# A change to a kernel

A Trainium2 kernel in raw Bass. Each change is traced through the code before it is run; then its result is given, and at the end why.

## The inputs

From the reference program:

~~~python
kernel_name = 'mk_recurrent_d2_jaxref_r8_8caf19'
~~~

The reference program's inputs, by name, type and shape:

~~~text
L0_attn_x: float32 [16, 256, 128]
L0_attn_W_w: float32 [384, 128]
L0_attn_W_b: float32 [384]
L0_attn_proj_w: float32 [128, 128]
L0_attn_proj_b: float32 [128]
L0_attn_ln_g: float32 [128]
L0_attn_ln_b: float32 [128]
L0_attn_rpb: float32 [511, 16]
L0_ffn_gate_W: float32 [128, 8]
L0_ffn_gate_b: float32 [8]
L0_ffn_W1: float32 [8, 128, 512]
L0_ffn_b1: float32 [8, 512]
L0_ffn_W2: float32 [8, 512, 128]
L0_ffn_b2: float32 [8, 128]
L1_attn_W_Q: float32 [128, 128]
L1_attn_W_K: float32 [128, 128]
L1_attn_W_V: float32 [128, 128]
L1_ffn_Wr: float32 [128, 8]
L1_ffn_rb: float32 [8]
L1_ffn_W1: float32 [8, 128, 256]
L1_ffn_W2: float32 [8, 256, 128]
L1_ffn_W3: float32 [8, 128, 256]
L1_ffn_Ws1: float32 [128, 256]
L1_ffn_Ws2: float32 [256, 128]
L1_ffn_Ws3: float32 [128, 256]
~~~

## The kernel

This version passes the check below. Parts that the changes do not touch are left out, as marked.

~~~python
from contextlib import ExitStack
import numpy as np
import concourse.bass as bass
from concourse import mybir
F32 = mybir.dt.float32
BF16 = mybir.dt.bfloat16
I32 = mybir.dt.int32
ALU = mybir.AluOpType
ACT = mybir.ActivationFunctionType
X = mybir.AxisListType.X
P = 128
B, S = 16, 256
NT = B * S // P
GT = 4
NG = NT // GT
H, HD = 16, 8
E = 8
F0 = 512
F1 = 256
SLOTS = 256
SHARED = B * S // SLOTS
ROUTED0 = (B * S + E * (SLOTS - 1)) // SLOTS
ROUTED1 = (2 * B * S + E * (SLOTS - 1)) // SLOTS
# ... lines 24 to 26 left out
XROW = P + 16
WCOLS1 = 6 * P
FIRST = 13
TOPS = 4
OF_DVE1 = tuple(range(6, B))
GATES = (0, 3, 1, 4, 2, 5, 6, 7)
LN_EPS = 1e-5
BIG = 1e30
# ... lines 35 to 41 stand in the diff
class Sems:
    before = None
    def __init__(self, nc, _):
        self.nc, self.stack, self.all = nc, ExitStack(), []
        self.old, Sems.before = Sems.before, self
    def __call__(self, name):
        self.all.append(self.stack.enter_context(self.nc.semaphore(name)))
        return self.all[-1]
# ... lines 50 to 57 left out
class Bias:
    def __init__(self, nc, ctx):
        self.q = ctx.enter_context(nc.sbuf_tensor("bias_q", [P, H, S], F32))
def build_constants(nc, R, D, bias):
    with ExitStack() as ctx:
# ... lines 63 to 66 left out
        bias_in, stats_ok, mv_ok = sem("c_bias_in"), sem("c_stats_ok"), sem("c_mv_ok")
        eps_ok, rstd_ok = sem("c_eps_ok"), sem("c_rstd_ok")
# ... lines 69 to 72 left out
        loads = [(R.gate_w[0][:], D["gate_W"]), (R.gate_w[1][:], D["Wr"]),
                 (R.gb[:], bass.AP(tensor=D["gate_b"].tensor, offset=0, ap=[[0, P], [1, E]])),
                 (R.rb[:], bass.AP(tensor=D["rb"].tensor, offset=0, ap=[[0, P], [1, E]])),
                 (R.w_qkv[:], D["w_qkv"]), (R.b_qk[:], D["b_qk"]),
                 (R.b_v[:], D["b_v"]), (R.w_proj[:], D["w_proj"]),
                 (R.b_proj[:], bass.AP(tensor=D["b_proj"].tensor, offset=0, ap=[[0, P], [1, P]])),
                 (R.ln_g[:], bass.AP(tensor=D["ln_g"].tensor, offset=0, ap=[[0, P], [1, P]])),
                 (R.ln_b[:], bass.AP(tensor=D["ln_b"].tensor, offset=0, ap=[[0, P], [1, P]])),
                 (R.w_x1[:], D["w_x1"])]
        @block.sync
        def _(sp):
# ... lines 84 to 87 left out
            sp.dma_start(bias.q[:], D["rpb_rows"]).then_inc(bias_in, 16)
# ... lines 89 to 91 left out
        def _(pool):
            pool.memset(R.blank[:], 0.0).then_inc(flags, 1)
            pool.memset(R.xn[:, :, P:XROW], 0.0).then_inc(flags, 1)
# ... lines 95 to 117 left out
        def _(dve):
            dve.memset(R.zero32[:], 0.0)
            dve.wait_ge(x_in, 16)
            with dve.Fori(0, NG) as g:
                for k in range(GT):
                    dve.bn_stats(stats[:, bass.ds(GT * g + k, 1), :], R.x[:, GT * g + k, :]).then_inc(stats_ok, 1)
            dve.wait_ge(stats_ok, NT)
            for t in range(NT):
                dve.bn_aggr(R.mean_var[:, t, :], stats[:, t, :]).then_inc(mv_ok, 1)
            dve.wait_ge(loaded, 16 * len(loads))
            dve.tensor_copy(bv_wide[:], R.b_v[:].to_broadcast([P, P])).then_inc(bv_wide_ok, 1)
# ... lines 129 to 134 left out
def wait_if(eng, sem, value):
    if not isinstance(value, int) or value > 0:
        eng.wait_ge(sem, value)
# ... lines 138 to 141 left out
def row_rstd(pool, R, mv_ok, eps_ok, rstd_ok):
    pool.wait_ge(mv_ok, NT)
    pool.tensor_tensor(R.var_eps[:], R.mean_var[:, :, 1], R.eps[:].to_broadcast([P, NT]), ALU.add).then_inc(eps_ok, 1)
    pool.wait_ge(eps_ok, 1)
    pool.tensor_tensor(R.rstd[:], R.var_eps[:], R.neg_half[:].to_broadcast([P, NT]), ALU.pow).then_inc(rstd_ok, 1)
def layer_norm_gate(nc, R, D, bias):
    tag = "n0_"
    with ExitStack() as ctx:
        sem = Sems(nc, ctx)
        ctx.callback(sem.done)
        def sb(name, shape, dt=F32):
            return ctx.enter_context(nc.sbuf_tensor(tag + name, shape, dt))
        xn = [sb(f"xn{u}", [P, GT, P]) for u in range(2)]
        xt = [sb(f"xt{u}", [P, GT * P]) for u in range(2)]
# ... lines 156 to 158 left out
        turned, xt_ok = sem.pair(tag + "turned"), sem.pair(tag + "xt_ok")
# ... lines 160 to 164 left out
        def _(sp):
            sem.clear_old(sp)
            def pair(sp, j):
                for u in range(2):
# ... lines 169 to 172 left out
                    sp.dma_start(R.xt[:, bass.ds(GT * P * g, GT * P)], xt[u][:]).then_inc(xt_kept[u], 16)
# ... lines 174 to 178 left out
        def _(dve):
            def centre(dve, j):
                for u in range(2):
                    wait_if(dve, turned[u], j)
                    wait_if(dve, xn_kept[u], 16 * j)
                    for k in range(GT):
                        t = GT * (2 * j + u) + k
                        dve.tensor_scalar(xn[u][:, k, :], R.x[:, t, :], R.mean_var[:, t, 0:1],
                                          R.rstd[:, bass.ds(t, 1)], ALU.subtract, ALU.mult).then_inc(xn_ok[u], 1)
# ... lines 188 to 212 left out
        def _(pe):
            def turn(pe, j):
                for u in range(2):
# ... lines 216 to 219 left out
                    mm.then_inc(turned[u], 1)
# ... lines 221 to 233 left out
        def _(act):
            def pair(act, j):
                for u in range(2):
                    wait_if(act, turned[u], j + 1)
                    wait_if(act, gated[u], j)
                    wait_if(act, xt_kept[u], 16 * j)
                    act.activation(xt[u][:], pt[u][:], ACT.Copy).then_inc(xt_ok[u], 1)
            pairs_of_groups(act, pair)
def route(nc, R, D, layer, f):
# ... lines 243 to 245 left out
    with ExitStack() as ctx:
        sem = Sems(nc, ctx)
        ctx.callback(sem.done)
        def sb(name, shape, dt=F32):
            return ctx.enter_context(nc.sbuf_tensor(tag + name, shape, dt))
# ... lines 251 to 258 left out
        tiles, last, start = sb("tiles", [P, E]), sb("last", [P, E]), sb("start", [P, E])
        before = sb("before", [P, ROUTED1, E])
# ... lines 261 to 265 left out
        zeroed = sem(tag + "zeroed")
        if layer == 1:
# ... lines 268 to 272 left out
            down_ok, y_ok = sem(tag + "down_ok"), sem(tag + "y_ok")
# ... lines 274 to 325 left out
        def _(sp):
            sem.clear_old(sp)
            if layer == 0:
                sp.wait_ge(zeroed, blank_slots(sp, R, D["slots0"], ROUTED0, zeroed))
        @block.gpsimd
        def _(pool):
# ... lines 332 to 336 left out
            else:
                for i in range(SHARED0):
# ... lines 339 to 341 left out
                    pool.tensor_tensor(hid[u][:], lin[u][:], pre[u][:], ALU.mult).then_inc(hid_ok, 1)
        @block.scalar
        def _(act):
            def read_up(i):
# ... lines 346 to 349 left out
                act.activation(lin[u][:], ph[u][0][:], ACT.Copy).then_inc(read_ok, 1)
            def read_y(i):
                act.wait_ge(down_ok, i + 1)
                act.activation(f.shared[:, 2 * i:2 * i + 2, :], py[i % 2][:, 0:2 * P].rearrange("p (k d) -> p k d", k=2),
                               ACT.Copy).then_inc(y_ok, 1)
# ... lines 355 to 361 left out
        def _(pe):
# ... lines 363 to 369 left out
            def down(i):
                u = i % 2
                wait_if(pe, y_ok, i - 1)
                pe.wait_ge(hid_ok, i + 1)
                for k in range(2):
                    for c in range(2):
                        at = c * SLOTS + k * P
# ... lines 377 to 394 left out
def blank_slots(eng, R, slots, tiles, done):
    n = 4
    for i in range(0, tiles, n):
        m = (min(i + n, tiles) - i) * SLOTS // P
        eng.dma_start(slots[i * SLOTS:i * SLOTS + m * P, 0:P].rearrange("(n p) d -> p n d", p=P),
                      R.blank[:].unsqueeze(1).to_broadcast([P, m, P])).then_inc(done, 16)
    return 16 * -(-tiles // n)
# ... lines 402 to 405 left out
def experts0(nc, R, D):
    tag = "e0_"
    tiles, ahead, C = ROUTED0, AHEAD[0], F0 // P
    with ExitStack() as ctx:
        sem = Sems(nc, ctx)
        ctx.callback(sem.done)
        def sb(name, shape, n=2, dt=F32):
            return [ctx.enter_context(nc.sbuf_tensor(f"{tag}{name}{u}", shape, dt)) for u in range(n)]
# ... lines 414 to 424 left out
        py = [ctx.enter_context(nc.psum_tensor(f"{tag}py{u}", [P, 512], F32)) for u in range(2)]
        in_ok = [sem(f"{tag}in_ok{r}") for r in range(ahead)]
        stored = [sem(f"{tag}stored{r}") for r in range(ahead)]
        turned, x_ok, up_ok, pre_ok = sem(tag + "turned"), sem(tag + "x_ok"), sem(tag + "up_ok"), sem(tag + "pre_ok")
        hid_ok, down_ok, y_ok = sem(tag + "hid_ok"), sem(tag + "down_ok"), sem(tag + "y_ok")
# ... lines 430 to 432 left out
        def over_tiles(eng, do, until=rounds, begin=0):
            at = begin
            if begin == 0:
                for r in range(ahead):
                    do(eng, 0, r)
                at = 1
# ... lines 439 to 449 left out
        def load(sp, j, r):
# ... lines 451 to 456 left out
            sp.dma_start(b_down[r][:], D["b2"][bass.ds(e, 1), :].to_broadcast([P, P])).then_inc(in_ok[r], 16)
        @block.sync
        def _(sp):
# ... lines 460 to 463 left out
            def tile(sp, j, r):
                i = ahead * j + r
                sp.wait_ge(y_ok, i + 1)
# ... lines 467 to 473 left out
        def turn(pe, j, r):
# ... lines 475 to 479 left out
            mm.then_inc(turned, 1)
# ... lines 481 to 490 left out
        def down(pe, j, r):
            i, u = ahead * j + r, r % 2
            wait_if(pe, y_ok, i - 1)
# ... lines 494 to 511 left out
        def x_copy(act, j, r):
            j, r, i = ring(j, r)
            act.wait_ge(turned, i + 1)
            wait_if(act, up_ok, 2 * (i - 1))
            act.activation(x_t[r % 2][:], pt[:, 0:SLOTS], ACT.Copy).then_inc(x_ok, 1)
# ... lines 517 to 535 left out
        def vector_up(dve, j, r):
# ... lines 537 to 539 left out
            for n in range(2):
                dve.wait_ge(up_ok, 2 * i + n + 1)
                wait_if(dve, hid_ok, 2 * (i - 1))
                dve.tensor_tensor(pre[u][:, 2 * n:2 * n + 2, :], ph[u][n][:],
                                  w[r][:, b_up + 2 * n:b_up + 2 * n + 2].unsqueeze(2).to_broadcast([P, 2, SLOTS]),
                                  ALU.add).then_inc(pre_ok, 1)
        def vector_down(dve, j, r):
# ... lines 547 to 550 left out
            dve.tensor_tensor(y_out[r][:], got, b_down[r][:].unsqueeze(1).to_broadcast([P, 2, P]), ALU.add
                              ).then_inc(y_ok, 1)
# ... lines 553 to 560 left out
def combine0(nc, R, D, f):
# ... lines 562 to 564 left out
    with ExitStack() as ctx:
# ... lines 566 to 568 left out
        def sb(name):
            return [ctx.enter_context(nc.sbuf_tensor(f"{tag}{name}{r}", [P, P], F32)) for r in range(ring)]
# ... lines 571 to 575 left out
        stats_ok, mv_ok = sem(tag + "stats_ok"), sem(tag + "mv_ok")
        eps_ok, rstd_ok = sem(tag + "eps_ok"), sem(tag + "rstd_ok")
        xn_ok, turned, xt_ok = sem(tag + "xn_ok"), sem(tag + "turned"), sem(tag + "xt_ok")
# ... lines 579 to 581 left out
        def _(pool):
            def inverse_std(o):
                tiles = slice(octet * o, octet * (o + 1))
                pool.wait_ge(mv_ok, octet * (o + 1))
                pool.tensor_tensor(R.var_eps[:, tiles], R.mean_var[:, tiles, 1], R.eps[:].to_broadcast([P, octet]),
                                   ALU.add).then_inc(eps_ok, 1)
                pool.wait_ge(eps_ok, o + 1)
                pool.tensor_tensor(R.rstd[:, tiles], R.var_eps[:, tiles], R.neg_half[:].to_broadcast([P, octet]),
                                   ALU.pow).then_inc(rstd_ok, 1)
# ... lines 591 to 608 left out
        def _(act):
            def copy_xt(g):
                act.wait_ge(turned, g + 1)
                act.activation(R.xt[:, GT * P * g:GT * P * (g + 1)], pt[g % 2][:], ACT.Copy).then_inc(xt_ok, 1)
# ... lines 613 to 625 left out
        def _(pe):
            def turn(g):
# ... lines 628 to 632 left out
                mm.then_inc(turned, 1)
            def router(g):
# ... lines 635 to 637 left out
                for k in range(GT):
                    t = GT * g + k
                    mm = pe.matmul(pg[g % 2][:, k * E:(k + 1) * E], R.xt[:, t * P:(t + 1) * P], R.gate_w[1][:],
# ... lines 641 to 648 left out
        def _(dve):
            def add(t):
# ... lines 651 to 654 left out
                dve.tensor_tensor(prod[r][:], R.s[:, t, :], gate[r][:], ALU.mult).then_inc(prod_ok, 1)
# ... lines 656 to 658 left out
                dve.tensor_tensor(R.x[:, t, :], R.x[:, t, :], prod[r][:], ALU.add).then_inc(x_ok, 1)
                if t:
                    aggregate(t - 1)
            def statistics(t):
                dve.wait_ge(x_ok, t + 1)
                dve.bn_stats(stats[:, t, :], R.x[:, t, :]).then_inc(stats_ok, 1)
            def aggregate(t):
                dve.wait_ge(stats_ok, t + 1)
                dve.bn_aggr(R.mean_var[:, t, :], stats[:, t, :]).then_inc(mv_ok, 1)
            def centre(t):
                dve.wait_ge(rstd_ok, t // octet + 1)
                dve.tensor_scalar(R.xn[:, t, 0:P], R.x[:, t, :], R.mean_var[:, t, 0:1], R.rstd[:, t:t + 1],
                                  ALU.subtract, ALU.mult).then_inc(xn_ok, 1)
            def logits(g):
                dve.wait_ge(gated, g + 1)
                dve.tensor_scalar(R.logits[:, GT * g:GT * (g + 1), :],
                                  pg[g % 2][:, 0:GT * E].rearrange("p (k e) -> p k e", e=E), SCALE1, None, ALU.mult
                                  ).then_inc(logits_ok, 1)
            for t in range(NT + behind):
                if t < NT:
                    add(t)
                if t == NT - 1:
                    statistics(t)
                    aggregate(t)
                if t >= behind:
                    centre(t - behind)
                    if (t - behind) % GT == GT - 1 and t - behind >= 2 * GT:
                        logits((t - behind) // GT - 2)
            logits(NG - 2)
# ... lines 688 to 695 stand in the diff
        def sb(name, shape, dt=F32):
            return ctx.enter_context(nc.sbuf_tensor(tag + name, shape, dt))
        def ps(name):
            return ctx.enter_context(nc.psum_tensor(tag + name, [P, 512], F32))
        part = [sb(f"part{u}", [P, PARTS, 2 * S], BF16) for u in range(2)]
        qst = [sb(f"qst{u}", [KROWS, H, S], BF16) for u in range(2)]
        kst = [sb(f"kst{u}", [KROWS, H, S], BF16) for u in range(2)]
        va = [sb(f"va{u}", [P, 2, 2, 2, QUAD, 32]) for u in range(2)]
        low = [sb(f"low{r}", [P, QUAD, P]) for r in range(args)]
        high = [sb(f"high{r}", [P, QUAD, S]) for r in range(args)]
        top = [sb(f"top{r}", [P, 2, QUAD]) for r in range(args)]
        prob = [[sb(f"prob{u}{x}", [P, S + P]) for x in range(QUAD)] for u in range(2)]
        o_raw, o_n, o_t = sb("o_raw", [P, 2, S]), sb("o_n", [P, 2, P]), sb("o_t", [P, S])
        rden = sb("rden", [P, 2 * H])
# ... lines 710 to 723 stand in the diff
        y = p_misc[:, S:2 * S].rearrange("p (t d) -> p t d", t=2)
        def at_parts(b, k, f):
            return ((b % 2 * 2 + k) * 2 + f) * PARTS * P // 2 * S
        def spill(sp, b):
            u = b % 2
            sp.wait_ge(s["part3"], b + 1)
            for f in range(2):
                wait_if(sp, stacked[u][f], 64 * (b // 2))
# ... lines 732 to 736 left out
        def stack(sp, b, f):
            u = b % 2
            wait_if(sp, s["scored"], H * (b - 2) + HALF * (f + 1))
            sp.wait_ge(spilled[u][f], 32 * (b // 2 + 1))
            heads = slice(HALF * f, HALF * (f + 1))
            src = bass.AP(tensor=D["parts"].tensor, offset=at_parts(b, 1, f),
                          ap=[[0, PARTS], [HALF * S, PARTS * HD], [1, HALF * S]])
            sp.dma_start(kst[u][:, heads, :], src).then_inc(stacked[u][f], 16)
            for i in range(PARTS):
                src = bass.AP(tensor=D["parts"].tensor, offset=at_parts(b, 0, f) + i * P // 2 * S,
# ... lines 747 to 752 stand in the diff
            for b in range(B):
# ... lines 754 to 775 stand in the diff
            b, h = m // quads, QUAD * (m % quads) + x
# ... lines 777 to 797 stand in the diff
            pe.transpose(bank[:, S:S + P], high[r][:, x, P:S], R.ident[:]).then_inc(s["turned"], 1)
# ... lines 799 to 806 stand in the diff
                    pe.wait_ge(s["ones_ok"], 4)
                wait_if(pe, s["o_raw_ok"], b)
            def early(x, start, stop):
                return pe.matmul(p_o[32 * x:32 * (x + 1), S * i2:S * (i2 + 1)], va[b % 2][:, 0, i1, i2, x, :],
                                 prob[m % 2][x][:, 0:S], start=start, stop=stop)
            def late(x):
                return pe.matmul(p_o[32 * x:32 * (x + 1), S * i2 + P:S * (i2 + 1)], va[b % 2][:, 1, i1, i2, x, :],
                                 prob[m % 2][x][:, S:S + P], start=False, stop=False)
            if i1 == 0:
                for x in range(QUAD):
                    early(x, True, False)
            for x in range(QUAD):
                mm = late(x)
            if i1 == 1:
                for x in range(QUAD):
                    mm = early(x, False, True)
# ... lines 823 to 829 stand in the diff
                    mm = pe.transpose(p_misc[:, at:at + P], o_raw[:, i2, q * P:(q + 1) * P], R.ident[:])
            mm.then_inc(s["o_turned"], 1)
        def turn_on(pe, b):
            pe.wait_ge(s["on_ok"], b + 1)
            for q in range(2):
                mm = pe.transpose(p_misc[:, q * P:(q + 1) * P], o_n[:, q, :], R.ident[:])
            mm.then_inc(s["on_turned"], 1)
        def project_o(pe, b):
            pe.wait_ge(s["o_t_ok"], b + 1)
            for q in range(2):
                mm = pe.matmul(p_misc[:, S + q * P:S + (q + 1) * P], o_t[:, q * P:(q + 1) * P], R.w_proj[:],
                               start=True, stop=True)
            mm.then_inc(s["projected"], 1)
        @block.tensor
        def _(pe):
            for b in range(3):
                project(pe, b)
                if b == 0:
                    values(pe, 0)
            for m in range(2):
                for x in range(QUAD):
                    score(pe, m, x)
            for n in range(last + 8):
                b, g = divmod(n, quads)
                for x in range(QUAD):
                    if n + 2 < last:
# ... lines 856 to 865 stand in the diff
                    turn_on(pe, b - 1)
                if g == 3 and 0 <= b - 1 < B:
                    project_o(pe, b - 1)
                if 1 <= n <= last:
                    weigh(pe, n - 1)
        def first_part(act, b):
            act.wait_ge(s["qk_mm"], b + 1)
            for f in range(2):
                wait_if(act, spilled[b % 2][f], 32 * (b // 2))
            for k in range(2):
                act.activation(part[b % 2][:, 0, k * S:(k + 1) * S], p_qk[:, k * S:(k + 1) * S], ACT.Identity,
                               bias=R.b_qk[:, k:k + 1]).then_inc(s["part1"], 1)
        def second_part(act, b):
            act.wait_ge(s["rest_ok"], 2 * (b + 1))
            act.activation(part[b % 2][:, 1, :], p_qk[:], ACT.Copy).then_inc(s["part2"], 1)
        def read_v(act, b):
            act.wait_ge(s["v_mm"], b + 1)
            wait_if(act, s["weighed"], quads * (b - 1))
            if b < 2:
                act.wait_ge(s["ones_ok"], 4)
            for k in range(2):
# ... lines 887 to 893 stand in the diff
            act.wait_ge(s["max_ok"], 2 * (QUAD * m + x + 1))
# ... lines 895 to 910 stand in the diff
            act.activation(o_raw[:].rearrange("p i q -> p (i q)"), p_o[:], ACT.Copy).then_inc(s["o_raw_ok"], 1)
        def copy_ot(act, b):
            act.wait_ge(s["on_turned"], b + 1)
            wait_if(act, s["projected"], b)
            act.activation(o_t[:], p_misc[:, 0:S], ACT.Copy).then_inc(s["o_t_ok"], 1)
        @block.scalar
        def _(act):
            for b in range(3):
                first_part(act, b)
# ... lines 920 to 947 stand in the diff
                                         ).then_inc(s["rest_ok"], 1)
        def third_part(dve, b):
            dve.wait_ge(s["part2"], b + 1)
            dve.tensor_tensor(part[b % 2][:, 2, :], p_qk[:], part[b % 2][:, 1, :], ALU.subtract
                              ).then_inc(s["part3"], 1)
        def row_max(dve, m, x):
            h, r = QUAD * (m % quads) + x, m % args
            n = QUAD * m + x
            if x == 0:
# ... lines 957 to 963 stand in the diff
            dve.wait_ge(s["o_turned"], b + 1)
            got = p_misc[:].rearrange("p (n c) -> p n c", c=2 * HD)
            dve.reciprocal(rden[:].unsqueeze(2), got[:, :, HD:HD + 1]).then_inc(s["rden_ok"], 1)
            dve.wait_ge(s["rden_ok"], b + 1)
            wait_if(dve, s["on_turned"], b)
            dve.tensor_tensor(o_n[:].rearrange("p q (n d) -> p (q n) d", d=HD), got[:, :, 0:HD],
                              rden[:].unsqueeze(2).to_broadcast([P, 2 * H, HD]), ALU.mult).then_inc(s["on_ok"], 1)
# ... lines 971 to 976 stand in the diff
        def aggregate(dve, b):
            dve.wait_ge(s["stats_ok"], 2 * (b + 1))
# ... lines 979 to 994 stand in the diff
                    row_max(dve, m, x)
# ... lines 996 to 1036 stand in the diff
                pool.memset(va[u][:], 0.0).then_inc(s["zeros_ok"], 1)
            pool.wait_ge(s["zeros_ok"], 2)
            for u in range(2):
                for k in range(2):
                    whole = va[u][:, k, :, :, :, :]
                    ones = bass.AP(tensor=whole.tensor, offset=whole.offset + HD,
                                   ap=[whole.ap[0], [2 * QUAD * 32 + 2 * HD, 2], [32, 2 * QUAD]])
                    pool.memset(ones, 1.0).then_inc(s["ones_ok"], 1)
            pool.memset(tails[:], 0.0).then_inc(s["tails_ok"], 1)
# ... lines 1046 to 1057 stand in the diff
    tag = "h1_"
    tiles, ahead, C = ROUTED1, AHEAD[1], F1 // P
    with ExitStack() as ctx:
        sem = Sems(nc, ctx)
        ctx.callback(sem.done)
        def sb(name, shape, n=None, dt=F32):
            if n is None:
                return ctx.enter_context(nc.sbuf_tensor(tag + name, shape, dt))
            return [ctx.enter_context(nc.sbuf_tensor(f"{tag}{name}{u}", shape, dt)) for u in range(n)]
        w = sb("w", [P, WCOLS1], ahead)
        x_in = sb("x_in", [P, 2, XROW], ahead)
        y_out = sb("y_out", [P, 2, P], ahead)
        x_t = sb("x_t", [P, SLOTS], 2)
        hid, pre = sb("hid", [P, C, SLOTS], 2), sb("pre", [P, C, SLOTS], 2)
# ... lines 1072 to 1074 left out
        prob, decayed = sb("prob", [P, 2, S]), sb("decayed", [P, 2, S])
        prob_t = sb("prob_t", [P, 2, S], 2)
        top = sb("top", [P, 2, GT, P], TOPS)
        hit, best = sb("hit", [P, NT, E]), sb("best", [P, NT])
        top_logit = sb("top_logit", [P, NT], 2)
        bank = [ctx.enter_context(nc.psum_tensor(f"{tag}k{n}", [P, 512], F32)) for n in range(8)]
        pt, ph, py = bank[0], [[bank[1], bank[2]], [bank[3], bank[4]]], [bank[5], bank[6]]
        p_v, p_a, p_b, p_s, p_p, p_o = bank[0], bank[1], bank[2], bank[3:5], bank[5:7], bank[7]
        s = {n: sem(tag + n) for n in (
            "sh_up", "sh_pre", "sh_hid", "sh_down", "sh_y",
            "turned", "x_ok", "up_ok", "pre_ok", "hid_ok", "down_ok", "y_ok",
            "steps", "diff_ok", "exps", "renamed",
            "qk_mm", "along_ok", "across_ok", "qk_ok", "v_mm", "v_ok", "scored", "max_ok", "prob_ok",
            "decayed_ok", "p_turned", "p_turned_ok", "summed", "rden_ok", "s_ok",
# ... lines 1089 to 1095 left out
        own = range(SHARED0, SHARED)
        n_own = len(own)
        first, rest = range(0, FIRST), range(FIRST, B)
# ... lines 1099 to 1103 left out
        def load_x(sp, i):
            r = i % ahead
            wait_if(sp, sent[r], 32 * (i // ahead))
            sp.dma_start(x_in[r][:], D["slots1"][SLOTS * i:SLOTS * (i + 1), :].rearrange("(t p) d -> p t d", p=P)
                         ).then_inc(x_ready[r], 16)
        def load_top(sp, g):
            r = g % TOPS
            wait_if(sp, s["mixed"], GT * (g - TOPS + 1))
            for n in range(2):
                at = n * B * S + GT * P * g
# ... lines 1114 to 1119 left out
        def _(sp):
# ... lines 1121 to 1136 left out
            for b in range(B):
                if b in OF_DVE1:
                    sp.wait_ge(s["dve_x"], 1 + OF_DVE1.index(b))
# ... lines 1140 to 1144 left out
        def _(pool):
# ... lines 1146 to 1148 left out
            def send_out(i):
                r = i % ahead
                pool.wait_ge(s["y_ok"], i + 1)
# ... lines 1152 to 1155 left out
            def decay_it(b):
                pool.wait_ge(s["prob_ok"], 2 * (b + 1))
                wait_if(pool, s["p_turned"], b)
                pool.tensor_tensor(decayed[:], prob[:], f.decay[:], ALU.mult).then_inc(s["decayed_ok"], 1)
            def gated(b):
                g, of = b // 2, slice(2 * b, 2 * b + 2)
                pool.wait_ge(s["gate_ok"], GATES.index(g) + 1)
                pool.wait_ge(s["s_ok"], 2 * (b + 1))
# ... lines 1164 to 1166 left out
                pool.tensor_tensor(R.x[:, of, :], R.x[:, of, :], R.s[:, of, :], ALU.add).then_inc(s["pool_x"], 1)
            halves = [range(0, NT // 2), range(NT // 2, NT)]
            def pace(n):
                if 2 <= n < 2 * n_own and n % 2 == 0:
                    pool.wait_ge(s["sh_down"], n // 2)
                if n >= 2 * n_own and (n - 2 * n_own) % 3 == 0:
                    pool.wait_ge(s["scored"], min((n - 2 * n_own) // 3 + 1, FIRST))
# ... lines 1174 to 1207 left out
        def turn(pe, i):
# ... lines 1209 to 1211 left out
            if i == 0:
                pe.wait_ge(s["v_ok"], FIRST)
            for k in range(2):
                mm = pe.transpose(pt[:, k * P:(k + 1) * P], x_in[r][:, k, 0:P], R.ident[:])
            mm.then_inc(s["turned"], 1)
        def up(pe, i):
# ... lines 1218 to 1223 left out
            if i == 1:
                pe.wait_ge(s["prob_ok"], 2 * FIRST)
# ... lines 1226 to 1229 left out
        def down(pe, i):
            r, u = i % ahead, i % 2
            wait_if(pe, s["y_ok"], i - 1)
# ... lines 1233 to 1252 left out
        def values(pe, b):
            wait_if(pe, s["v_ok"], b)
            if b == FIRST:
                pe.wait_ge(s["x_ok"], tiles)
            for k in range(2):
                at = S * b + k * P
                mm = pe.matmul(p_v[:, k * P:(k + 1) * P], R.xt[:, at:at + P], R.w_x1[:, 4 * P:5 * P],
                               start=True, stop=True)
            mm.then_inc(s["v_mm"], 1)
        def score(pe, b):
            u = b % 2
            pe.wait_ge(s["qk_ok"], b + 1)
            wait_if(pe, s["prob_ok"], 2 * (b - 1))
# ... lines 1266 to 1270 left out
            mm.then_inc(s["scored"], 1)
        def turn_p(pe, b):
# ... lines 1273 to 1277 left out
            if b == FIRST:
                pe.wait_ge(s["y_ok"], tiles)
# ... lines 1280 to 1284 left out
        def weigh(pe, b):
            u = b % 2
            pe.wait_ge(s["p_turned_ok"], b + 1)
            pe.wait_ge(s["v_ok"], b + 1)
            wait_if(pe, s["s_ok"], 2 * b)
# ... lines 1290 to 1335 left out
        def x_copy(act, i):
            act.wait_ge(s["turned"], i + 1)
            wait_if(act, s["up_ok"], i - 1)
            act.activation(x_t[i % 2][:], pt[:, 0:SLOTS], ACT.Copy).then_inc(s["x_ok"], 1)
# ... lines 1340 to 1344 left out
        def read_v(act, b):
            u = b % 2
            act.wait_ge(s["v_mm"], b + 1)
            wait_if(act, s["summed"], b - 1)
            act.activation(v[u][:].rearrange("p t d -> p (t d)"), p_v[:, 0:S], ACT.Copy).then_inc(s["v_ok"], 1)
        def exponent(act, b):
            act.wait_ge(s["max_ok"], b + 1)
            wait_if(act, s["decayed_ok"], b)
            wait_if(act, s["rden_ok"], b)
            for k in range(2):
                act.activation(prob[:, k, :], p_s[b % 2][:, k * S:(k + 1) * S], ACT.Exp, bias=neg_max[:, k:k + 1],
                               accum_out=total[:, k:k + 1]).then_inc(s["prob_ok"], 1)
# ... lines 1357 to 1362 left out
        def out(act, b):
            act.wait_ge(s["summed"], b + 1)
            act.wait_ge(s["rden_ok"], b + 1)
            for k in range(2):
                act.activation(R.s[:, 2 * b + k, :], p_o[:, k * P:(k + 1) * P], ACT.Copy,
                               scale=rden[b % 2][:, k:k + 1]).then_inc(s["s_ok"], 1)
        def gate_all(act):
            act.wait_ge(s["mixed"], NT)
            for g in GATES:
                of = slice(GT * g, GT * (g + 1))
                act.activation(f.shared[:, of, :], f.shared[:, of, :], ACT.Silu).then_inc(s["gate_ok"], 1)
# ... lines 1374 to 1387 left out
        def _(act):
            for i in own:
                sh_gate(act, i)
            for n in range(2):
                act.wait_ge(s["diff_ok"], n + 1)
                act.activation(R.weight[n][:], top_logit[n][:], ACT.Exp).then_inc(s["exps"], 1)
# ... lines 1394 to 1404 left out
        def sh_mult(dve, i):
# ... lines 1406 to 1408 left out
            dve.tensor_tensor(hid[u][:].rearrange("p c s -> p (c s)"), ph[u][0][:],
                              pre[u][:].rearrange("p c s -> p (c s)"), ALU.mult).then_inc(s["sh_hid"], 1)
# ... lines 1411 to 1415 left out
        def mult(dve, i):
# ... lines 1417 to 1421 left out
            dve.tensor_tensor(hid[u][:].rearrange("p c s -> p (c s)"), ph[u][0][:],
                              pre[u][:].rearrange("p c s -> p (c s)"), ALU.mult).then_inc(s["hid_ok"], 1)
        def read_y(dve, i):
# ... lines 1425 to 1427 left out
            dve.tensor_copy(y_out[r][:], py[u][:, 0:2 * P].rearrange("p (k d) -> p k d", k=2)
                            ).then_inc(s["y_ok"], 1)
        def rotate(dve, b):
            dve.wait_ge(s["qk_mm"], b + 1)
            wait_if(dve, s["qk_ok"], b)
            dve.tensor_tensor(along[:], p_a[:], f.cos_sin[:, 0, :], ALU.mult).then_inc(s["along_ok"], 1)
            dve.tensor_tensor(across[:], p_b[:], f.cos_sin[:, 1, :], ALU.mult).then_inc(s["across_ok"], 1)
        def add_across(dve, b):
            dve.wait_ge(s["across_ok"], b + 1)
            wait_if(dve, s["scored"], b - 1)
# ... lines 1438 to 1502 left out
        def _(dve):
# ... lines 1504 to 1519 left out
            for n, b in enumerate(OF_DVE1):
                of = slice(2 * b, 2 * b + 2)
# ... lines 1522 to 1529 left out
        def sb(name, shape):
            return ctx.enter_context(nc.sbuf_tensor("f_" + name, shape, F32))
# ... lines 1532 to 1538 left out
        self.scattered, self.zeroed = sem("scattered"), sem("zeroed")
        self.arrived = [sem(f"arrived{r}") for r in range(8)]
        def sb(name, shape, dt=F32):
            return ctx.enter_context(nc.sbuf_tensor("k_" + name, shape, dt))
        self.x, self.xn, self.s = sb("x", [P, NT, P]), sb("xn", [P, NT, XROW]), sb("s", [P, NT, P])
        self.xt = sb("xt", [P, B * S])
        self.gate_w = [sb(f"gate_w{n}", [P, E]) for n in range(2)]
        self.gb, self.rb = sb("gb", [P, E]), sb("rb", [P, E])
        self.w_qkv, self.b_qk, self.b_v = sb("w_qkv", [P, 3 * P]), sb("b_qk", [P, 2]), sb("b_v", [P, 1])
        self.w_proj, self.b_proj = sb("w_proj", [P, P]), sb("b_proj", [P, P])
        self.ln_g, self.ln_b = sb("ln_g", [P, P]), sb("ln_b", [P, P])
# ... lines 1550 to 1554 left out
        self.blank = sb("blank", [P, P])
        self.mean_var, self.var_eps, self.rstd = sb("mean_var", [P, NT, 2]), sb("var_eps", [P, NT]), sb("rstd", [P, NT])
# ... lines 1557 to 1563 left out
def build(nc, D):
    D["slots0"] = nc.dram_tensor("slots0", [ROUTED0 * SLOTS, P], F32, kind="Internal").ap()
    D["slots1"] = nc.dram_tensor("slots1", [ROUTED1 * SLOTS, XROW], F32, kind="Internal").ap()
    D["slots_out"] = nc.dram_tensor("slots_out", [ROUTED0 * SLOTS, P], F32, kind="Internal").ap()
    D["tok1"] = nc.dram_tensor("tok1", [(2 * B + ROUTED1) * S, P], F32, kind="Internal").ap()
    D["parts"] = nc.dram_tensor("parts", [2 * PARTS * 2 * P, S], BF16, kind="Internal").ap()
    Sems.before = None
    with ExitStack() as ctx:
        R = Resident(nc, ctx)
        with ExitStack() as first:
            bias = Bias(nc, first)
# ... lines 1575 to 1583 left out
def xpos_tables():
    f = np.float32
    scale_vec = (np.arange(0, P, 2, dtype=f) + f(0.4 * P)) / f(1.4 * P)
    scale = scale_vec[None, :] ** (np.arange(S, dtype=f) / f(512.0))[:, None]
# ... lines 1588 to 1595 left out
def kernel(**inputs):
# ... lines 1597 to 1632 left out
    D = {k: nc.dram_tensor("in_" + k, v.shape, mybir.dt.from_np(v.dtype), kind="ExternalInput").ap()
         for k, v in arrays.items()}
    D["out"] = nc.dram_tensor("out_0", (B * S, P), F32, kind="ExternalOutput").ap()
# ... lines 1636 to 1639 left out
~~~

## The check

Each version is built for the chip and then run in the instruction-level simulator with its race detector on. The run must end, and the outputs must be finite and agree with the reference within bounds. A version can fail by a data race, a semaphore race, a deadlock, NaN or inf, wrong values, a read of memory that it has not written, or a refusal by the build. The simulator fills memory that was never written with NaN and refuses most reads of bytes that still belong to an earlier tile. The race detector takes semaphore waits and drains, with what follows from them, as order. Queue order serves between TensorE's matmuls and transposes, except in the row-tile case below; on another engine it does not order a compute instruction's write after an earlier compute instruction's read, whatever the distance. It also counts as data races, when nothing orders them, two engines on one PSUM bank and 32-partition quadrant, reads included; two matmuls from different row tiles of one tiling mode into one bank and quadrant; and two Pool instructions in which different Q7 cores both read or both write the same 16 partitions, the cores being counted from each operand's start partition. A wait on an engine's compute instruction covers its earlier compute instructions. Most reads of SBUF or PSUM bytes last written under another tensor's name are refused, padding included.

## Change 1, to the kernel above

~~~diff
--- before.py
+++ after.py
@@ -35,7 +35,7 @@
 PARTS = 3
 KROWS = PARTS * PARTS * HD
 QUAD = 4
-OF_DVE = 8
+EXP_FIRST = ()
 HALF = H // 2
 SCALE0 = -float(1.0 / np.sqrt(np.float32(P)))
 SCALE1 = 1.0 / float(np.sqrt(P))
@@ -688,8 +688,9 @@
             logits(NG - 1)
 def attention0(nc, R, D, bias):
     tag = "a0_"
-    quads, args = H // QUAD, 3
+    quads, args, banks = H // QUAD, 3, 3
     last = B * quads
+    subtracted = QUAD - len(EXP_FIRST)
     with ExitStack() as ctx:
         sem = Sems(nc, ctx)
         ctx.callback(sem.done)
@@ -710,14 +711,14 @@
         stats, mean_var = sb("stats", [P, 2, 6]), sb("mean_var", [P, 2, 2])
         tails = sb("tails", [P, 2 * ROUTED1, XROW - P])
         var_eps, rstd = sb("var_eps", [P, 2]), sb("rstd", [P, 2])
-        yn, yg = sb("yn", [P, 2, P]), sb("yg", [P, 2, P])
-        p_qk, p_misc, p_v, p_o = ps("p_qk"), ps("p_misc"), ps("p_v"), ps("p_o")
-        p_s = [ps(f"p_s{r}") for r in range(2)]
+        yg = sb("yg", [P, 2, P])
+        p_qk, p_misc, p_o = ps("p_qk"), ps("p_misc"), ps("p_o")
+        p_s = [ps(f"p_s{r}") for r in range(banks)]
         p_t = [ps(f"p_t{r}") for r in range(2)]
         s = {n: sem(tag + n) for n in (
             "zeros_ok", "ones_ok", "tails_ok", "qk_mm", "part1", "part2", "part3", "rest_ok", "v_mm", "v_ok", "scored", "max_ok",
-            "exp_ok", "turned", "act_prob_ok", "dve_prob_ok", "weighed", "o_raw_ok", "o_turned", "rden_ok", "on_ok", "on_turned",
-            "o_t_ok", "projected", "y_ok", "stats_ok", "mv_ok", "eps_ok", "rstd_ok", "yn_ok", "yg_ok", "s_ok")}
+            "low_ok", "exp_ok", "turned", "prob_ok", "weighed", "o_raw_ok", "o_turned", "rden_ok", "on_ok", "on_turned",
+            "o_t_ok", "projected", "y_ok", "stats_ok", "mv_ok", "eps_ok", "rstd_ok", "yg_ok", "s_ok")}
         spilled = [[sem(f"{tag}spilled{u}{f}") for f in range(2)] for u in range(2)]
         stacked = [[sem(f"{tag}stacked{u}{f}") for f in range(2)] for u in range(2)]
         block = ctx.enter_context(nc.Block())
@@ -747,6 +748,12 @@
                               ap=[[0, PARTS], [HALF * S, HD], [1, HALF * S]])
                 sp.dma_start(qst[u][PARTS * HD * i:PARTS * HD * (i + 1), heads, :], src
                              ).then_inc(stacked[u][f], 16)
+        def blank_piece(sp, n):
+            rows = ROUTED1 * SLOTS // P
+            of = range(n * rows // (B - 2), (n + 1) * rows // (B - 2))
+            to = D["slots1"][P * of[0]:P * (of[-1] + 1), :].rearrange("(n p) d -> p n d", p=P)
+            sp.dma_start(to[:, :, 0:P], R.blank[:].unsqueeze(1).to_broadcast([P, len(of), P])).then_inc(R.zeroed, 16)
+            sp.dma_start(to[:, :, P:XROW], tails[:, of[0]:of[-1] + 1, :]).then_inc(R.zeroed, 16)
         @block.sync
         def _(sp):
             sem.clear_old(sp)
@@ -754,22 +761,26 @@
                 spill(sp, b)
                 stack(sp, b, 0)
                 stack(sp, b, 1)
-                if b == 3:
-                    blank = blank_slots(sp, R, D["slots1"], ROUTED1, R.zeroed)
+                if b == 2:
                     sp.wait_ge(s["tails_ok"], 2)
-                    sp.dma_start(D["slots1"][:, P:XROW].rearrange("(n p) d -> p n d", p=P), tails[:]
-                                 ).then_inc(R.zeroed, 16)
-            sp.wait_ge(R.zeroed, blank + 16)
+                if b >= 2:
+                    blank_piece(sp, b - 2)
+            sp.wait_ge(R.zeroed, 16 * 2 * (B - 2))
         def project(pe, b):
             wait_if(pe, s["part3"], b)
+            if b >= 3:
+                pe.wait_ge(s["v_ok"], 2 * (b - 1))
             pe.matmul(p_qk[:, 0:S], R.w_qkv[:, 0:P], R.xt[:, S * b:S * (b + 1)], start=True, stop=True)
             pe.matmul(p_qk[:, S:2 * S], R.w_qkv[:, P:2 * P], R.xt[:, S * b:S * (b + 1)], start=True, stop=True
                       ).then_inc(s["qk_mm"], 1)
+        def values_in(b):
+            return p_qk if b else p_o
         def values(pe, b):
-            wait_if(pe, s["v_ok"], 2 * b)
+            if b:
+                pe.wait_ge(s["part3"], min(b + 2, B))
             for k in range(2):
                 at = S * b + k * P
-                mm = pe.matmul(p_v[:, k * P:(k + 1) * P], R.xt[:, at:at + P], R.w_qkv[:, 2 * P:3 * P],
+                mm = pe.matmul(values_in(b)[:, k * P:(k + 1) * P], R.xt[:, at:at + P], R.w_qkv[:, 2 * P:3 * P],
                                start=True, stop=True)
             mm.then_inc(s["v_mm"], 1)
         def score(pe, m, x):
@@ -777,21 +788,17 @@
             n = H * b + h
             if h % HALF == 0:
                 pe.wait_ge(stacked[b % 2][h // HALF], 64 * (b // 2 + 1))
-            wait_if(pe, s["max_ok"], 2 * (n - 1))
+            wait_if(pe, s["max_ok"], 2 * (n - banks + 1))
             q, k = qst[b % 2][:, h, :], kst[b % 2][:, h, :]
-            pe.matmul(p_s[n % 2][:, 0:S], q[:, P:S], k, start=True, stop=True)
-            pe.matmul(p_s[n % 2][:, S:S + P], q[:, 0:P], k[:, 0:P], start=True, stop=True).then_inc(s["scored"], 1)
-        def copied_by(n):
-            return "dve" if n % OF_DVE == OF_DVE - 1 else "act"
-        def wait_copied(eng, n):
-            who = copied_by(n)
-            of_dve = n // OF_DVE
-            eng.wait_ge(s[who + "_prob_ok"], of_dve + 1 if who == "dve" else n + 1 - of_dve)
+            pe.matmul(p_s[n % banks][:, 0:S], q[:, P:S], k, start=True, stop=True)
+            pe.matmul(p_s[n % banks][:, S:S + P], q[:, 0:P], k[:, 0:P], start=True, stop=True).then_inc(s["scored"], 1)
         def turn(pe, m, x):
             n = QUAD * m + x
-            pe.wait_ge(s["exp_ok"], 2 * (n + 1))
-            if n >= 2:
-                wait_copied(pe, n - 2)
+            if x in EXP_FIRST:
+                pe.wait_ge(s["exp_ok"], 2 * (len(EXP_FIRST) * m + EXP_FIRST.index(x) + 1))
+            else:
+                pe.wait_ge(s["low_ok"], 2 * (m + 1))
+            wait_if(pe, s["prob_ok"], n - 1)
             r, bank = m % args, p_t[n % 2]
             pe.transpose(bank[:, 0:P], low[r][:, x, :], R.ident[:])
             pe.transpose(bank[:, P:S], high[r][:, x, 0:P], R.ident[:])
@@ -799,8 +806,7 @@
         def weigh(pe, m):
             b, g = divmod(m, quads)
             i2, i1 = divmod(g, 2)
-            for x in range(QUAD):
-                wait_copied(pe, QUAD * m + x)
+            pe.wait_ge(s["prob_ok"], QUAD * (m + 1))
             if g == 0:
                 pe.wait_ge(s["v_ok"], 2 * (b + 1))
                 if b < 2:
@@ -823,7 +829,7 @@
             mm.then_inc(s["weighed"], 1)
         def turn_o(pe, b):
             pe.wait_ge(s["o_raw_ok"], b + 1)
-            wait_if(pe, s["yn_ok"], 2 * b)
+            wait_if(pe, s["yg_ok"], 2 * b)
             for q in range(2):
                 for i2 in range(2):
                     at = (2 * q + i2) * P
@@ -856,10 +862,10 @@
                         score(pe, n + 2, x)
                     if n < last:
                         turn(pe, n, x)
+                if g == 1 and b + 1 < B:
+                    values(pe, b + 1)
                 if g == 2 and 3 <= b + 3 < B:
                     project(pe, b + 3)
-                if g == 3 and b + 1 < B:
-                    values(pe, b + 1)
                 if g == 1 and 0 <= b - 1 < B:
                     turn_o(pe, b - 1)
                 if g == 2 and 0 <= b - 1 < B:
@@ -887,7 +893,8 @@
                 whole = va[b % 2][:, k, :, :, :, :]
                 own = bass.AP(tensor=whole.tensor, offset=whole.offset,
                               ap=[whole.ap[0], [2 * QUAD * 32 + 2 * HD, 2], [32, 2 * QUAD], [1, HD]])
-                act.activation(own, p_v[:, k * P:(k + 1) * P].rearrange("p (i m d) -> p i m d", i=2, d=HD), ACT.Copy
+                act.activation(own, values_in(b)[:, k * P:(k + 1) * P].rearrange("p (i m d) -> p i m d", i=2, d=HD),
+                               ACT.Copy
                                ).then_inc(s["v_ok"], 1)
         def exponent(act, m, x):
             r = m % args
@@ -895,16 +902,15 @@
             for t, arg in ((1, high[r]), (0, low[r])):
                 act.activation(arg[:, x, :], arg[:, x, :], ACT.Exp, bias=top[r][:, t, x:x + 1], scale=-1.0
                                ).then_inc(s["exp_ok"], 1)
-        def copy_prob(eng, m, x, who):
+        def numerator(act, m, x):
             n = QUAD * m + x
-            if copied_by(n) != who:
-                return
-            eng.wait_ge(s["turned"], n + 1)
-            wait_if(eng, s["weighed"], m - 1)
-            if who == "act":
-                eng.activation(prob[m % 2][x][:], p_t[n % 2][:, 0:S + P], ACT.Copy).then_inc(s["act_prob_ok"], 1)
+            act.wait_ge(s["turned"], n + 1)
+            wait_if(act, s["weighed"], m - 1)
+            if x in EXP_FIRST:
+                act.activation(prob[m % 2][x][:], p_t[n % 2][:, 0:S + P], ACT.Copy).then_inc(s["prob_ok"], 1)
             else:
-                eng.tensor_copy(prob[m % 2][x][:], p_t[n % 2][:, 0:S + P]).then_inc(s["dve_prob_ok"], 1)
+                act.activation(prob[m % 2][x][:], p_t[n % 2][:, 0:S + P], ACT.Exp, scale=-1.0
+                               ).then_inc(s["prob_ok"], 1)
         def copy_o(act, b):
             act.wait_ge(s["weighed"], quads * (b + 1))
             wait_if(act, s["o_turned"], b)
@@ -920,28 +926,28 @@
                 second_part(act, b)
                 if b == 0:
                     read_v(act, 0)
-            for x in range(QUAD):
+            for x in EXP_FIRST:
                 exponent(act, 0, x)
             for n in range(last + 8):
                 b, g = divmod(n, quads)
                 for x in range(QUAD):
-                    if n + 1 < last:
-                        exponent(act, n + 1, x)
                     if n < last:
-                        copy_prob(act, n, x, "act")
-                    if x == 0 and g == 0 and b > 0 and b < B:
-                        read_v(act, b)
+                        numerator(act, n, x)
+                    if n + 1 < last and x + 2 - QUAD in range(len(EXP_FIRST)):
+                        exponent(act, n + 1, EXP_FIRST[x + 2 - QUAD])
+                    if x == 0 and g == 2 and b + 1 < B:
+                        read_v(act, b + 1)
                     if x == 0 and g == 1 and 0 <= b - 1 < B:
                         copy_o(act, b - 1)
                     if x == 0 and g == 3 and 0 <= b - 1 < B:
                         copy_ot(act, b - 1)
-                    if x == 0 and g == 3 and b + 3 < B:
+                    if x == 1 and g == 3 and b + 3 < B:
                         first_part(act, b + 3)
                     if x == 1 and g == 0 and 3 <= b + 2 < B:
                         second_part(act, b + 2)
-        def rest(dve, b):
-            dve.wait_ge(s["part1"], 2 * (b + 1))
-            for k in range(2):
+        def rest(dve, b, of):
+            for k in of:
+                dve.wait_ge(s["part1"], 2 * b + k + 1)
                 cols = slice(k * S, (k + 1) * S)
                 dve.scalar_tensor_tensor(out=p_qk[:, cols], in0=p_qk[:, cols], scalar=R.b_qk[:, k:k + 1],
                                          in1=part[b % 2][:, 0, cols], op0=ALU.add, op1=ALU.subtract
@@ -957,7 +963,7 @@
                 wait_if(dve, s["turned"], QUAD * (m - args + 1))
             dve.wait_ge(s["scored"], n + 1)
             for t, cols, at, out in ((1, slice(0, S), slice(0, S), high[r]), (0, slice(S, S + P), slice(P, S), low[r])):
-                dve.tensor_tensor_reduce(out=out[:, x, :], in0=p_s[n % 2][:, cols], in1=bias.q[:, h, at],
+                dve.tensor_tensor_reduce(out=out[:, x, :], in0=p_s[n % banks][:, cols], in1=bias.q[:, h, at],
                                          scale=1.0, scalar=3.0e38, op0=ALU.add, op1=ALU.min,
                                          accum_out=top[r][:, t, x:x + 1]).then_inc(s["max_ok"], 1)
         def normalise(dve, b):
@@ -971,6 +977,7 @@
         def residual(dve, b):
             dve.wait_ge(s["projected"], b + 1)
             dve.tensor_tensor(y, y, R.s[:, 2 * b:2 * b + 2, :], ALU.add).then_inc(s["y_ok"], 1)
+        def measure(dve, b):
             dve.wait_ge(s["y_ok"], b + 1)
             for k in range(2):
                 dve.bn_stats(stats[:, k, :], y[:, k, :]).then_inc(s["stats_ok"], 1)
@@ -979,16 +986,20 @@
             wait_if(dve, s["eps_ok"], b)
             for k in range(2):
                 dve.bn_aggr(mean_var[:, k, :], stats[:, k, :]).then_inc(s["mv_ok"], 1)
-        def centre(dve, b):
+        def centre(dve, b, k):
+            dve.wait_ge(s["mv_ok"], 2 * (b + 1))
+            wait_if(dve, s["s_ok"], 2 * b)
+            dve.scalar_tensor_tensor(out=yg[:, k, :], in0=y[:, k, :], scalar=mean_var[:, k, 0:1], in1=R.ln_g[:],
+                                     op0=ALU.subtract, op1=ALU.mult).then_inc(s["yg_ok"], 1)
+        def affine(dve, b, k):
+            dve.wait_ge(s["yg_ok"], 2 * b + k + 1)
             dve.wait_ge(s["rstd_ok"], b + 1)
-            wait_if(dve, s["yg_ok"], b)
-            for k in range(2):
-                dve.tensor_scalar(yn[:, k, :], y[:, k, :], mean_var[:, k, 0:1], rstd[:, k:k + 1],
-                                  ALU.subtract, ALU.mult).then_inc(s["yn_ok"], 1)
+            dve.scalar_tensor_tensor(out=R.s[:, 2 * b + k, :], in0=yg[:, k, :], scalar=rstd[:, k:k + 1], in1=R.ln_b[:],
+                                     op0=ALU.mult, op1=ALU.add).then_inc(s["s_ok"], 1)
         @block.vector
         def _(dve):
             for b in range(2):
-                rest(dve, b)
+                rest(dve, b, (0, 1))
                 third_part(dve, b)
             for m in range(2):
                 for x in range(QUAD):
@@ -996,41 +1007,43 @@
             for n in range(last + 8):
                 b, g = divmod(n, quads)
                 if n == 0:
-                    rest(dve, 2)
+                    rest(dve, 2, (0, 1))
                     third_part(dve, 2)
                 for x in range(QUAD):
                     if n + 2 < last:
                         row_max(dve, n + 2, x)
-                    if n < last:
-                        copy_prob(dve, n, x, "dve")
-                    if x == 0 and g == 2 and 0 <= b - 1 < B:
+                    if 0 <= b - 2 < B:
+                        if (g, x) == (0, 0):
+                            residual(dve, b - 2)
+                        if (g, x) == (0, 1):
+                            measure(dve, b - 2)
+                        if (g, x) == (0, 2):
+                            aggregate(dve, b - 2)
+                        if (g, x) in ((1, 0), (1, 1)):
+                            centre(dve, b - 2, x)
+                        if (g, x) in ((1, 2), (1, 3)):
+                            affine(dve, b - 2, x - 2)
+                    if (g, x) == (2, 0) and 0 <= b - 1 < B:
                         normalise(dve, b - 1)
-                    if x == 0 and g == 0 and 0 <= b - 2 < B:
-                        residual(dve, b - 2)
-                    if x == 1 and g == 0 and 0 <= b - 2 < B:
-                        aggregate(dve, b - 2)
-                    if x == 0 and g == 1 and 0 <= b - 2 < B:
-                        centre(dve, b - 2)
-                    if x == 2 and g == 3 and b + 3 < B:
-                        rest(dve, b + 3)
-                    if x == 3 and g == 0 and 3 <= b + 2 < B:
+                    if (g, x) in ((3, 2), (3, 3)) and b + 3 < B:
+                        rest(dve, b + 3, (x - 2,))
+                    if (g, x) == (0, 3) and 3 <= b + 2 < B:
                         third_part(dve, b + 2)
+        def subtract_max(pool, m):
+            r = m % args
+            pool.wait_ge(s["max_ok"], 2 * (QUAD * m + subtracted))
+            for t, arg, w in ((1, high[r], S), (0, low[r], P)):
+                pool.tensor_tensor(arg[:, 0:subtracted, :], arg[:, 0:subtracted, :],
+                                   top[r][:, t, 0:subtracted].unsqueeze(2).to_broadcast([P, subtracted, w]),
+                                   ALU.subtract).then_inc(s["low_ok"], 1)
         def inverse_std(pool, b):
             pool.wait_ge(s["mv_ok"], 2 * (b + 1))
             pool.tensor_tensor(var_eps[:], mean_var[:, :, 1], R.eps[:].to_broadcast([P, 2]), ALU.add
                                ).then_inc(s["eps_ok"], 1)
             pool.wait_ge(s["eps_ok"], b + 1)
-            wait_if(pool, s["yn_ok"], 2 * b)
+            wait_if(pool, s["s_ok"], 2 * b)
             pool.tensor_tensor(rstd[:], var_eps[:], R.neg_half[:].to_broadcast([P, 2]), ALU.pow
                                ).then_inc(s["rstd_ok"], 1)
-        def affine(pool, b):
-            pool.wait_ge(s["yn_ok"], 2 * (b + 1))
-            wait_if(pool, s["s_ok"], b)
-            pool.tensor_tensor(yg[:], yn[:], R.ln_g[:].unsqueeze(1).to_broadcast([P, 2, P]), ALU.mult
-                               ).then_inc(s["yg_ok"], 1)
-            pool.wait_ge(s["yg_ok"], b + 1)
-            pool.tensor_tensor(R.s[:, 2 * b:2 * b + 2, :], yg[:], R.ln_b[:].unsqueeze(1).to_broadcast([P, 2, P]),
-                               ALU.add).then_inc(s["s_ok"], 1)
         @block.gpsimd
         def _(pool):
             for u in range(2):
@@ -1046,12 +1059,14 @@
             pool.wait_ge(s["tails_ok"], 1)
             pool.iota(tails[:, :, 0:1].bitcast(I32), [[P, 2 * ROUTED1], [0, 1]], base=2 * B * S, channel_multiplier=1
                       ).then_inc(s["tails_ok"], 1)
+            for m in range(2):
+                subtract_max(pool, m)
             for n in range(last + 8):
                 b, g = divmod(n, quads)
+                if n + 2 < last:
+                    subtract_max(pool, n + 2)
                 if g == 0 and 0 <= b - 2 < B:
                     inverse_std(pool, b - 2)
-                if g == 1 and 0 <= b - 2 < B:
-                    affine(pool, b - 2)
                 if g % 2 == 1 and b < B:
                     scatter(pool, R, D, (2 * b + g // 2,))
 def second_half(nc, R, D, f):
~~~

### Trace

1. The hunks in order.
   - `OF_DVE` goes and `EXP_FIRST = ()` comes.
   - `attention0` gains `banks = 3` and `subtracted = 4`.
   - `yn` and PSUM `p_v` go. `p_s` has three banks. `low_ok` and `prob_ok` are new, and `yn_ok` and the two copy semaphores go.
   - `blank_piece` spreads the blanking of `slots1` over b = 2..15.
   - `project` waits on `v_ok`, and `values` writes `p_o` (b = 0) or `p_qk`.
   - `score` uses `n % banks`, `turn` waits on `low_ok` and `prob_ok`, and `weigh` waits on `prob_ok`.
   - `turn_o` waits on `yg_ok`, and `values` moves to g == 1.
   - `read_v` reads the new bank, and `numerator` does the Exp from `p_t`.
   - The ACT loop is re-placed, and `rest` takes `of` and waits inside the loop.
   - `measure`, `centre` and `affine` run per k on DVE. `subtract_max` is new on Pool, and Pool's `affine` goes.

2. PSUM count: `p_qk`, `p_misc`, `p_o`, three `p_s` and two `p_t` make 8 tensors of [P, 512] F32. Each is 2 KiB per partition, so one bank each, and all 8 banks are filled. `yn` is gone and no SBUF tensor is added, so space closes.

3. Softmax arithmetic. `row_max` stores arg = score + bias with `top` = min. The old form was exp(-arg + top). Now Pool computes arg - top and `numerator` applies Exp with `scale=-1.0`, giving exp(top - arg), the same value. The transpose between them only moves elements. Pool touches SBUF only, in place, with all operands starting at partition 0.

4. Is the reuse of `low[r]`, `high[r]` and `top[r]` ordered? For m = 3, r = 0, `row_max` waits for `turned` >= 4*(3-3+1) = 4. Those turns waited for `low_ok` >= 2, which is both subtractions of m = 0, and these read `top[0]`. The chain DVE `max_ok` >= 8(m+1), Pool `low_ok` 2(m+1), PE, `turned` is complete. Closed.

5. Score banks. Score index N waits for `max_ok` >= 2(N-2), so row N-3, the last user of bank N % 3, is done. N = 3 waits for 2, both reads of row 0. `turn` for N waits for `prob_ok` >= N-1, so numerator N-2 has left `p_t[N % 2]`. `prob_ok` is incremented by ACT alone. `weigh(m)` waits for 4(m+1). `numerator` waits for `weighed` >= m-1 before overwriting `prob[m % 2]`. These hold.

6. `values` in borrowed banks. b = 0 writes `p_o`. `weigh(0)` waits for `v_ok` >= 2, after both reads. b = 1 at PE n = 1 waits for `part3` >= 3, the last DVE use of project 2. `read_v(1)` follows on ACT at n = 2, and `project(3)` waits for `v_ok` >= 4, met by 2 + 2. In the middle, `values(6)` (n = 21) waits for `part3` >= 8, third_part(7), issued at DVE n = 20; `project(8)` at n = 22 waits for `v_ok` >= 14, reads 0..6. At the end `values(15)` waits for min(17, 16) = 16, which is reached. No cycle here.

7. The changed `rest`. Before the change it had one wait, `dve.wait_ge(s["part1"], 2 * (b + 1))`, before both halves. Now it is `dve.wait_ge(s["part1"], 2 * b + k + 1)` inside the loop. The ACT side is `first_part`: for k in 0, 1 it reads `p_qk[:, k * S:(k + 1) * S]` and increments `part1` by one. For b = 0, k = 0, DVE waits for `part1` >= 1, which ACT's first activation supplies. ACT's second activation is then still to run and reads columns 256..511 of `p_qk`. DVE meanwhile reads and writes columns 0..255 through `out=p_qk[:, cols], in0=p_qk[:, cols]`. Do the two column ranges lie in different banks? `ps` allocates [P, 512] F32, one 2 KiB bank, and both accesses cover all four quadrants. The Trainium skill's PSUM page says any two engines on one bank and quadrant collide, disjoint columns included.

8. Does something else order that pair? ACT's second activation waits only for `qk_mm` and `spilled`, in front of its loop, and not for `rest_ok`. DVE's first half for b = 0 is preceded by nothing but the `part1` wait. The wait for 2 comes only before DVE's second half. So ACT k = 1 and DVE k = 0 are unordered, and they are back to back at the start of the block, so they overlap in time as well. The same holds for b = 1 and 2 through `rest(dve, b, (0, 1))`. For b >= 3, DVE x = 2 waits for 2b + 1 while ACT issues both activations together at x = 1 of g = 3. The pair stays open there too. The SBUF side is sound, since `part[..., 0, cols]` for k = 0 is complete; only the bank is at fault.

9. The norm chain on DVE. `centre` reads `y` (PSUM) and `R.ln_g` (SBUF), one PSUM tensor, which is legal. `affine` reads `yg` and `R.ln_b`, both at partition 0. (y - mean) * g * rstd + b is the old result. `centre(b)` waits for `s_ok` >= 2b, so the earlier `yg` is read. `aggregate(b)` waits for `stats_ok` of a later DVE instruction, which covers `centre(b-1)`'s read of `mean_var`. Its wait on `eps_ok` covers Pool's read. Pool's `rstd` write waits for `s_ok` >= 2b. `turn_o(b)` waits for `yg_ok` >= 2b, both centres of b-1, before writing `p_misc`. Sound.

10. Deadlock around `affine`. It runs at DVE n = 4b+1, x = 2 and needs `inverse_std(b-2)`. Pool issues that at n = 4b after `subtract_max(4b+2)`, whose rows DVE finished at n = 4b. `turn_o(b-1)` in the same n needs centres at x = 0 and 1. Those sit behind row_max(n+2, 0..1), whose scores PE issued earlier. No cycle.

11. Blanking. ROUTED1 = (8192 + 2040)//256 = 39, so rows = 78. Over 14 pieces the ranges run 0..4 up to 72..77, none empty, covering all 78. There are 28 DMAs and the wait is 16 * 2 * 14 = 448, the full total. `tails_ok` >= 2 is awaited at b = 2, before the first piece. Closed.

12. Weighing. Deadlock, arithmetic, space and operand legality all close. What stays open is the bank shared by ACT's second `first_part` activation and DVE's first `rest` half, present on every schedule and met in the first trip of `attention0`. The forecast is a data race of the PSUM bank kind on `p_qk`.

Verdict before the run: it fails with a data race (chance of passing: 4 in 100).

### Result

The version failed with a data race.

~~~text
PsumBankConflict: PSUM bank conflict (core 0): DVE READ(a0_p_qk) and the earlier Activation READ(a0_p_qk) both use PSUM bank 0, partitions 0-31, and nothing orders them: the earlier instruction is Activation instruction #10 and engine DVE is only synchronized with Activation instructions through #9.
Prior Instruction I-4087 : ACT Activation out=[dt.bfloat16@a0_part0_set+256:[[1536, 128], [1, 256]]] in=[dt.float32@a0_p_qk_set+256:[[512, 128], [1, 256]], dt.float32@k_b_qk_set+1:[[2, 128], [1, 1]], 1, 0] func=ActivationFunctionType.Identity  update:S[a0_part1]++1
Current Instruction I-5114 : DVE TensorScalarPtr wait:S[a0_part1]>=1 out=[dt.float32@a0_p_qk_set:[[512, 128], [1, 256]]] in=[dt.float32@a0_p_qk_set:[[512, 128], [1, 256]], dt.float32@k_b_qk_set:[[2, 128], [1, 1]], dt.bfloat16@a0_part0_set:[[1536, 128], [1, 256]]] op0=AluOpType.add reverse0=False op1=AluOpType.subtract reverse1=False apply_transpose=False is_tensor_scalar_addr=False is_scalar_tensor_tensor=True is_tensor_tensor_scan=False negate_second_output=False  update:S[a0_rest_ok]++1
~~~

## Trying a fix

Steps 7 and 8 found this: Activation instruction #10 reads `a0_p_qk` from column 256 while DVE, admitted by `a0_part1` >= 1 and ordered only through #9, works in the same PSUM bank 0. Each `rest` half must wait for both increments of its b.

~~~diff
--- before.py
+++ after.py
@@ -948,5 +948,5 @@
         def rest(dve, b, of):
             for k in of:
-                dve.wait_ge(s["part1"], 2 * b + k + 1)
+                dve.wait_ge(s["part1"], 2 * (b + 1))
                 cols = slice(k * S, (k + 1) * S)
                 dve.scalar_tensor_tensor(out=p_qk[:, cols], in0=p_qk[:, cols], scalar=R.b_qk[:, k:k + 1],
~~~

Count 2 * (b + 1) covers both activations of `first_part(b)`, so ACT has left the bank before either DVE half, in the opening calls and in the split calls at x = 2 and 3. ACT issues both activations together without waiting for `rest_ok`, so no cycle arises. Every other handover on `p_qk`, `p_misc` and the score banks recounts as ordered. The remaining risk is a fault in the new schedule that this early stop hid. Chance of passing: 88 in 100.

The patched version passed the check.

The pass confirms that the wait for `2 * (b + 1)` ends the conflict and that no second fault stood behind it in the simulator; the patched version was not run on a chip. It cures the fault: both ACT reads end before either DVE half. It gives up only the overlap of DVE's first half with ACT's second activation. For k = 1 the count is what it was, and the printed code shows no other place to mend.

## Why change 1 failed

The rule that decides the case is on the Trainium skill's PSUM page: two engines that access one bank and 32-partition quadrant at the same time collide, disjoint columns and two reads included. Before the change, one wait for both `part1` increments stood in front of the loop.

A chip can be harmed: by the same page, overlap raises `PSUM_COLLISION`, and colliding readers mostly get wrong data. The overlap on a chip was not run.

The trace in hindsight. Step 7 decided the case: it set the old wait for 2 * (b + 1) beside 2 * b + k + 1 and found one bank under both column ranges. Step 8 showed that no other wait orders the pair, and the message confirms it for b = 0. The same gap for b = 1, 2 and b >= 3 follows from the code, but the failing run stopped before reaching it. The patched version differs only in that wait, so its pass supports the closures of steps 4, 5, 6, 9, 10 and 11 in the simulator. Recounted: ROUTED1 = 39, 78 rows, 28 DMAs, 448; `project(8)` waits for 14.

To carry over. When one wait for a whole group is split into a wait per half so that a consumer starts sooner, check whether both halves lie in one PSUM bank and 32-partition quadrant. The other engine may still be on the second half, and disjoint columns do not keep the two apart.
